# A change to a kernel

A Trainium2 kernel in raw Bass. Each change is traced through the code before it is run; then its result is given, and at the end why.

## The inputs

From the reference program:

~~~python
kernel_name = 'mk_prb_d1_jaxref_r8_28bbe6'
~~~

The reference program's inputs, by name, type and shape:

~~~text
L0_attn_x: float32 [4, 512, 256]
L0_attn_wq: float32 [256, 256]
L0_attn_wk: float32 [256, 256]
L0_attn_wv: float32 [256, 256]
L0_attn_wo: float32 [256, 256]
L0_ffn_gate_w: float32 [64, 256]
L0_ffn_w_gate: float32 [64, 256, 176]
L0_ffn_w_up: float32 [64, 256, 176]
L0_ffn_w_down: float32 [64, 176, 256]
L0_ffn_sw_gate: float32 [256, 352]
L0_ffn_sw_up: float32 [256, 352]
L0_ffn_sw_down: float32 [352, 256]
~~~

## The kernel

This version passes the check below. Parts that the changes do not touch are left out, as marked.

~~~python
from contextlib import ExitStack
import concourse.bass as bass
from concourse import mybir
ALU = mybir.AluOpType
ACT = mybir.ActivationFunctionType
AX = mybir.AxisListType
F32 = mybir.dt.float32
BF16 = mybir.dt.bfloat16
U32 = mybir.dt.uint32
P = 128
B, S, D = 4, 512, 256
T = B * S
NC = T // P
CB = S // P
H, DK = 16, 16
HB = P // DK
E, TOPK, CAP, I = 64, 6, 32, 176
IH = I // 2
IS = 2 * I
EG = P // CAP
NG = E // EG
NU = B * 2
NA = 2 * NU
NT = 6
KQ = NT * DK
KM = KQ + 3
EPS = 1e-5
BIG = 3.0e38
SM = [(0, 128), (128, 128), (256, 96)]
NDV = 2 + 3 * EG
C_ID, C_COS, C_SIN, C_BASE, C_OWN, C_PERM, C_TRI, C_M1, C_M2, C_IDS, C_END = (
    0, 128, 640, 1152, 1216, 1220, 1348, 1476, 1604, 1732, 1764)
def score_fills():
    first = [(qc, h, n) for qc, n in ((0, 4), (1, 2), (2, 1), (3, 1)) for h in range(0, 4, n)]
    second = [(kc, h, n) for kc, n in ((0, 1), (1, 1), (2, 2), (3, 4)) for h in range(0, 4, n)]
    return first, second
FIRST, SECOND = score_fills()
NF = len(FIRST)
PT_OFF = [0, 4 * 512, 4 * (512 + 384), 4 * (512 + 384 + 256)]
PT_W = 4 * (512 + 384 + 256 + 128)
MAX_Q = ((0, 1, 2), (3, 4, 5), (6, 7, 8), (9, 10))
EXP_Q = ((), (0, 1, 2), (3, 4, 5, 6), (7, 8, 9, 10))
def schedule():
    out = [("wT", i) for i in range(5)]
    for c in range(NC):
        out.append(("xT", c))
        if c == CB:
            out.append(("proj", 0))
        if c == 2 * CB:
            out.append(("proj", 1))
        if c >= 1:
            out.append(("lg", c - 1))
    out += [("lg", NC - 1), ("route", 0)]
    out += [("att", (0, q)) for q in range(4)] + [("pos", 0), ("pos", 1), ("weights", 0)]
    out += [("oh", 0), ("oh", 1), ("mT", 0)]
    out += [("att", (1, q)) for q in range(4)]
    out += [("oh", 2), ("mT", 1), ("oh", 3), ("disp", 0), ("wperm", 0), ("slots", 0), ("proj", 2), ("V", 0)]
    for s in range(2, NA + 3):
        experts = []
        for g in (2 * (s - 2), 2 * (s - 2) + 1):
            experts.append([("xg", g), ("gu", g), ("aT", g), ("dn", g)] if g < NG else [])
        fill = []
        if s % 2 == 0 and 4 <= s and s // 2 + 1 < NU:
            fill.append(("proj", s // 2 + 1))
        if s % 4 == 1 and s < NA:
            fill.append(("V", s // 4))
        if 3 <= s < NA + 2 and s % 4 != 2:
            fill.append(("sh", ((s - 3) // 4, (s - 3) % 4)))
        if s >= 6 and s % 4 == 2:
            fill += [("fin", s - 6 + i) for i in range(CB)]
        if s < NA + 2:
            for q in range(4):
                out.append(("att", (s, q)))
                out += experts[0][q:q + 1]
        if s >= 3 and s % 2 == 1 and s < NA + 2:
            out.append(("norm", (s - 3) // 2))
        if s < NA:
            out += fill[:1] + [("mT", s)]
            fill = fill[1:]
        while experts[1] or fill:
            out += experts[1][:1] + fill[:1]
            experts[1], fill = experts[1][1:], fill[1:]
        if 11 <= s < 19:
            out += [("comb", 2 * (s - 11)), ("comb", 2 * (s - 11) + 1)]
        if 13 <= s < 18:
            out += [("store", 2 * (s - 13)), ("store", 2 * (s - 13) + 1)]
    out += [("store", c) for c in range(10, NC)]
    return out
SCHED = schedule()
RING = {"wT": (1, "act"), "xT": (1, "act"), "lg": (1, "act"), "pos": (1, "dve"), "wperm": (1, "act"),
        "proj": (4, "dve"), "V": (2, "act"), "mT": (1, "act"), "xg": (1, "act"), "gu": (1, "dve"),
        "aT": (1, "act"), "dn": (1, "act"), "sh": (2, "dve"), "fin": (1, "dve")}
EARLY_BANKS = 5
def ring_counts():
    fill, emptied, banks, before, count, last = {}, [], [], [], {"act": 0, "dve": 0}, {}
    early = True
    for stage in SCHED:
        early = early and stage[0] != "att"
        if stage[0] in RING:
            fill[stage] = len(emptied)
            k, engine = RING[stage[0]]
            for _ in range(k):
                n = len(emptied)
                count[engine] += 1
                emptied.append((engine, count[engine]))
                banks.append(n % (EARLY_BANKS if early else 2))
                before.append(last.get(banks[n]))
                last[banks[n]] = n
    return fill, emptied, banks, before
FILL, EMPTIED, BANKS, BEFORE = ring_counts()
LAST_EARLY = FILL[("pos", 0)] - 1
def program(nc, x, wq, wk, wv, wo, gate_w, w_gate, w_up, w_down, sw_gate, sw_up, sw_down, const, out):
    xn_rows = nc.dram_tensor("xn_rows", (T, D), F32, kind="Internal").ap()
    y_rows = nc.dram_tensor("y_rows", (1 + E * CAP, D), F32, kind="Internal").ap()
    parts_d = nc.dram_tensor("parts_d", (2, 2, 3, DK, HB, S), BF16, kind="Internal").ap()
    with ExitStack() as ctx:
        def sb(name, shape, dt=F32):
            return ctx.enter_context(nc.sbuf_tensor(name, shape, dt))
        def bank(name):
            return ctx.enter_context(nc.psum_tensor(name, [P, 512], F32))
        def sem(name):
            return ctx.enter_context(nc.semaphore(name))
        cst = sb("cst", [P, C_END])
        cstb = sb("cstb", [P, C_END - C_TRI], BF16)
# ... lines 125 to 134 left out
        acc = sb("acc", [P, NC, D])
# ... lines 136 to 141 left out
        newton = sb("newton", [P, B, CB])
        def carver(region):
            at = [0]
            def carve(n, dt=F32):
                lo = at[0]
                at[0] += n if dt == F32 else n // 2
                return region[:, lo:at[0]] if dt == F32 else region[:, lo:at[0]].bitcast(dt)
            return carve
        probs = sb("probs", [P, PT_W])
        att_mem = sb("att_mem", [P, CB * H * 32 + 2 * S + 3 * S])
        carve = carver(att_mem)
        vhat = carve(CB * H * 32).rearrange("p (c h w) -> p c h w", c=CB, h=H)
        aT = carve(2 * S).rearrange("p (k t) -> p k t", k=2)
        hT = carve(3 * S).rearrange("p (m t) -> p m t", m=3)
        carve = carver(att_mem)
        valid = carve(NC * E).rearrange("p (c e) -> p c e", c=NC)
        key = carve(NC * E).rearrange("p (c e) -> p c e", c=NC)
        pos1 = carve(NC * E, BF16).rearrange("p (c e) -> p c e", c=NC)
        disp = carve(NC * NG * NDV, BF16).rearrange("p (c g n) -> p c g n", c=NC, g=NG)
        carve = carver(att_mem)
        xn = carve(NC * D).rearrange("p (c d) -> p c d", c=NC)
        wgu_mem = sb("wgu_mem", [P, 2 * 2 * EG * 2 * I])
        carve = carver(wgu_mem)
        L = carve(NC * (E + 2)).rearrange("p (c e) -> p c e", c=NC)
        Lrep = carve(NC * (E + 2)).rearrange("p (c e) -> p c e", c=NC)
        mask = carve(NC * E, BF16).rearrange("p (c e) -> p c e", c=NC)
        cum = carve(NC * E, BF16).rearrange("p (c e) -> p c e", c=NC)
        ex = carve(NC * E).rearrange("p (c e) -> p c e", c=NC)
        carve = carver(wgu_mem)
        wraw = carve(8 * D).rearrange("p (w o d) -> p w o d", w=4, o=2)
        top8 = sb("top8", [P, NC, 8])
        negtop = sb("negtop", [P, NC])
        exsum = sb("exsum", [P, NC])
        rsum = sb("rsum", [P, NC])
        slot8 = sb("slot8", [P, NC, 8])
        slotu = sb("slotu", [P, NC, 8], U32)
        got = sb("got", [P, NG, NDV])
        tokf = sb("tokf", [P, NG])
        toku = sb("toku", [P, NG], U32)
        w3 = sb("w3", [P, NG, EG])
        wgot = sb("wgot", [P, NG])
        wslot = sb("wslot", [P, NG])
        xg = sb("xg", [P, 4, D])
        xgT = sb("xgT", [P, 2, 2, P])
        wgu = wgu_mem[:, :].rearrange("p (a g e k i) -> p a g e k i", a=2, g=2, e=EG, k=2)
        wdn = sb("wdn", [P, 2, EG, 2, D])
        onehot = wdn[:, :, :, :, :].rearrange("p a e k d -> p (a e k d)").bitcast(BF16).rearrange(
            "p (n k e) -> p n k e", k=CAP, e=EG)
        th = sb("th", [P, I])
        ga = sb("ga", [P, I])
        hx = sb("hx", [P, I])
        hxT = sb("hxT", [IH, 2, P])
        ys = sb("ys", [P, 2, D])
        zrow = sb("zrow", [1, D])
        tsh = sb("tsh", [P, S])
        gsh = sb("gsh", [P, S])
        rots = sb("rots", [P, 2, 2, S])
        rot1, rot2 = rots[:, 0, :, :], rots[:, 1, :, :]
        parts = sb("parts", [P, 2, 3, S], BF16)
# ... lines 201 to 209 left out
        ysum = wdn_flat[:, 2 * TOPK * D:(2 * TOPK + 1) * D]
        pmax = [bank(f"pmax{i}") for i in range(2)]
        psc = [bank(f"psc{i}") for i in range(2)]
        pO = bank("pO")
        pD = bank("pD")
        ring = [bank(f"ring{i}") for i in range(2)] + psc + [pO]
        c_in = sem("c_in"); w_in = sem("w_in"); sw_in = sem("sw_in")
        x_in = [sem(f"x_in{b}") for b in range(B)]
        xn_out = sem("xn_out")
        const_b = sem("const_b"); pool_set = sem("pool_set"); rotw = sem("rotw")
        var_ready = sem("var_ready"); std_ready = sem("std_ready")
        xn_ready = sem("xn_ready")
        ring_full = sem("ring_full"); act_emptied = sem("act_emptied"); dve_emptied = sem("dve_emptied")
        mask_ready = sem("mask_ready"); negtop_ready = sem("negtop_ready"); ex_ready = sem("ex_ready")
        cum_ready = sem("cum_ready"); onehot_ready = sem("onehot_ready"); onehot_used = sem("onehot_used")
        weights_ready = sem("weights_ready"); got_ready = sem("got_ready")
        slots_ready = sem("slots_ready"); tok_ready = sem("tok_ready")
        xg_in = [sem(f"xg_in{i}") for i in range(4)]
        wgu_in = [sem(f"wgu_in{i}") for i in range(2)]
        wdn_in = [sem(f"wdn_in{i}") for i in range(2)]
        tanh_ready = sem("tanh_ready"); hx_ready = sem("hx_ready")
        y_out = [sem(f"y_out{i}") for i in range(2)]
        z_out = sem("z_out")
        tsh_ready = sem("tsh_ready")
        rot_ready = sem("rot_ready"); parts_ready = sem("parts_ready")
        parts_out = sem("parts_out")
        qk_in = [sem(f"qk_in{i}") for i in range(2)]
        max_full = sem("max_full"); max_emptied = sem("max_emptied"); mp_ready = sem("mp_ready")
# ... lines 238 to 243 left out
        def emptied(eng, stage, k=None):
            n = FILL[stage] + (RING[stage[0]][0] - 1 if k is None else k)
            engine, count = EMPTIED[n]
            eng.wait_ge(act_emptied if engine == "act" else dve_emptied, count)
        def filled(eng, stage, k=0):
            n = FILL[stage] + k
            eng.wait_ge(ring_full, n + 1)
            return ring[BANKS[n]]
        order = {}
        for kind, arg in SCHED:
            order[(kind, arg)] = sum(1 for k2, _ in order if k2 == kind)
        ident = cst[:, C_ID:C_ID + P]
        tri = cstb[:, 0:P]
        mask_qk = cstb[:, P:2 * P]
        mask_kq = cstb[:, 2 * P:3 * P]
        ids = cstb[:, 3 * P:3 * P + 2 * NC].rearrange("p (c t) -> p c t", t=2)
        cosT = cst[:, C_COS:C_COS + S]
        sinT = cst[:, C_SIN:C_SIN + S]
        x_v = x.rearrange("b (c p) d -> b p c d", p=P)
        xn_v = xn_rows.rearrange("(b c p) d -> b p c d", p=P, c=CB)
        out_v = out.rearrange("b (c p) d -> b c p d", p=P)
        def acc_count(c, kind):
            n = 0
            for k2, a2 in SCHED:
                if k2 in ("fin", "comb"):
                    n += 1
                    if k2 == kind and a2 == c:
                        return n
        block = ctx.enter_context(nc.Block())
        @block.sync
        def _(sp):
            sp.dma_start(cst[:, :], const).then_inc(c_in, 16)
            for i, w in enumerate((wq, wk, wv, wo)):
                sp.dma_start(wraw[:, i, :, :], w.rearrange("(o p) d -> p o d", p=P)).then_inc(w_in, 16)
            sp.dma_start(graw[:, :], gate_w).then_inc(w_in, 16)
            for b in range(B):
                sp.dma_start(acc[:, CB * b:CB * b + CB, :], x_v[b]).then_inc(x_in[b], 16)
            sp.dma_start(swg[:, :, :], sw_gate.rearrange("(p k) i -> p k i", k=2)).then_inc(sw_in, 16)
            sp.dma_start(swu[:, :, :], sw_up.rearrange("(p k) i -> p k i", k=2)).then_inc(sw_in, 16)
            for m, (m0, mw) in enumerate(SM):
                sp.dma_start(swd[0:mw, m, :], sw_down[m0:m0 + mw, :]).then_inc(sw_in, 16)
            def load_experts(G):
                buf = G % 2
                if G >= 2:
                    emptied(sp, ("gu", G - 2))
                elif G == 0:
                    sp.wait_ge(weights_ready, 1)
                for i, w in enumerate((w_gate, w_up)):
                    sp.dma_start(wgu[:, buf, i, :, :, :].rearrange("p e k i -> p e (k i)"),
                                 w[EG * G:EG * G + EG].rearrange("e (p k) i -> p e (k i)", k=2)
                                 ).then_inc(wgu_in[buf], 16)
                if G >= 2:
                    emptied(sp, ("dn", G - 2))
                else:
                    sp.wait_ge(onehot_used, 4)
                sp.dma_start(wdn[0:IH, buf, :, :, :].rearrange("p e k d -> p e (k d)"),
                             w_down[EG * G:EG * G + EG].rearrange("e (p k) d -> p e (k d)", k=2)
                             ).then_inc(wdn_in[buf], 16)
            for kind, a in SCHED:
                if kind == "xT" and a % CB == 0:
                    b = a // CB
                    sp.wait_ge(xn_ready, CB * (b + 1))
                    sp.dma_start(xn_v[b], xn[:, CB * b:CB * b + CB, :]).then_inc(xn_out, 16)
                elif kind == "disp":
                    load_experts(0)
                    load_experts(1)
                    sp.wait_ge(pool_set, 1)
                    sp.dma_start(y_rows[0:1, :], zrow[:, :]).then_inc(z_out, 16)
                elif kind == "proj":
                    buf = a % 2
                    sp.wait_ge(parts_ready, a + 1)
                    if a >= 2:
                        sp.wait_ge(qk_in[buf], 9 * 16 * (a // 2))
                    for i in range(2):
                        for t in range(3):
                            sp.dma_start(parts_d[buf, i, t].rearrange("d h n -> h d n"),
                                         parts[:, i, t, :]).then_inc(parts_out, 16)
                    sp.wait_ge(parts_out, 6 * 16 * (a + 1))
                    if a >= 2:
                        sp.wait_ge(sc_full, NF * (2 * a - 2))
                    for t, src in enumerate((0, 0, 0, 1, 1, 2)):
                        sp.dma_start(q6[DK * t:DK * t + DK, buf, :, :], parts_d[buf, 0, src]
                                     ).then_inc(qk_in[buf], 16)
                    for t0, n in ((0, 3), (3, 2), (5, 1)):
                        sp.dma_start(k6[DK * t0:DK * (t0 + n), buf, :, :],
                                     parts_d[buf, 1, 0:n].rearrange("t d h n -> (t d) h n")
                                     ).then_inc(qk_in[buf], 16)
                elif kind == "dn":
                    emptied(sp, ("dn", a))
                    sp.dma_start(y_rows[1 + P * a:1 + P * a + P, :], ys[:, a % 2, :]).then_inc(y_out[a % 2], 16)
                    if a + 2 < NG:
                        load_experts(a + 2)
                elif kind == "store":
                    sp.wait_ge(acc_done, max(acc_count(a, "fin"), acc_count(a, "comb")))
                    sp.dma_start(out_v[a // CB, a % CB], acc[:, a, :]).then_inc(out_done, 16)
            sp.wait_ge(out_done, 16 * NC)
        @block.gpsimd
        def _(pool):
            links = [0]
            def link(ins):
                links[0] += 1
                ins.then_inc(pool_chain, 1)
                pool.wait_ge(pool_chain, links[0])
            nc.gpsimd.memset(zrow[:, :], 0.0).then_inc(pool_set, 1)
            nc.gpsimd.memset(onesb[:, :], 1.0).then_inc(pool_set, 1)
# ... lines 349 to 352 left out
            nc.gpsimd.memset(L[:, :, E:E + 2], BIG).then_inc(pool_set, 1)
            pool.wait_ge(pool_set, 5)
            nc.gpsimd.memset(k6[KQ:P, :, :, :], 1.0).then_inc(pool_set, 1)
            pool.wait_ge(pool_set, 6)
            nc.gpsimd.memset(cum[:, 0, :], 0.0).then_inc(pool_set, 1)
            def gather_tokens(G):
                if G >= 4:
                    emptied(pool, ("xg", G - 4))
                pool.indirect_dma_start(out=xg[:, G % 4, :], out_offset=None, in_=xn_rows,
                                        in_offset=bass.IndirectOffsetOnAxis(ap=toku[:, G:G + 1], axis=0)
                                        ).then_inc(xg_in[G % 4], 16)
            for kind, a in SCHED:
                if kind == "xT" and a == 1:
                    for i in range(2):
                        emptied(pool, ("wT", i))
                        for o in range(2):
                            nc.gpsimd.tensor_copy(wR[:, i, :, o::2], wT[:, i, :, 1 - o::2]).then_inc(rotw, 1)
                elif kind == "proj":
                    for i in range(2):
                        pool.wait_ge(rot_ready, 4 * a + 2 * i + 2)
                        if a >= 1 and i == 0:
                            pool.wait_ge(parts_out, 6 * 16 * a)
                        link(nc.gpsimd.tensor_add(rot1[:, i, :], rot1[:, i, :], rot2[:, i, :]))
                        link(nc.gpsimd.tensor_copy(parts[:, i, 0, :], rot1[:, i, :]))
# ... lines 377 to 380 left out
                                                       ALU.subtract)
                        if i == 0:
                            link(last)
                    last.then_inc(parts_ready, 1)
                elif kind == "disp":
                    pool.wait_ge(tok_ready, 1)
                    pool.wait_ge(xn_out, 16 * B)
                    for G in range(4):
                        gather_tokens(G)
                elif kind == "slots":
                    pool.wait_ge(onehot_used, 4)
                    pool.wait_ge(slots_ready, 1)
                    nc.gpsimd.memset(vhat[:, :, :, :], 0.0).then_inc(pool_set, 1)
                elif kind == "xg" and a + 4 < NG:
                    gather_tokens(a + 4)
                elif kind == "comb":
                    if a == 0:
                        pool.wait_ge(slots_ready, 1)
                        pool.wait_ge(z_out, 16)
                        for i in range(2):
                            pool.wait_ge(y_out[i], 16 * (NG // 2))
                    if a >= 2:
                        pool.wait_ge(gb_used, a - 1)
                    for k in range(TOPK):
                        pool.indirect_dma_start(out=gb[:, a % 2, k, :], out_offset=None, in_=y_rows,
                                                in_offset=bass.IndirectOffsetOnAxis(
                                                    ap=slotu[:, a, k:k + 1], axis=0)
                                                ).then_inc(gb_in[a % 2], 16)
        @block.scalar
        def _(act):
            act.wait_ge(c_in, 16)
            nc.scalar.activation(cstb[:, :], cst[:, C_TRI:C_END], ACT.Copy).then_inc(const_b, 1)
            nc.scalar.activation(identb[:, :], ident, ACT.Copy).then_inc(const_b, 1)
            tanhs = 0
            for kind, a in SCHED:
                if kind == "wT":
                    r = filled(act, (kind, a))
                    if a < 4:
                        nc.scalar.activation(wT[:, a, :, :].rearrange("p k d -> p (k d)"), r[:, :],
                                             ACT.Copy).then_inc(act_emptied, 1)
                    else:
                        nc.scalar.activation(gT[:, :, :].rearrange("p k e -> p (k e)"), r[:, 0:2 * E],
                                             ACT.Copy).then_inc(act_emptied, 1)
                elif kind == "xT":
                    if a == 0:
                        act.wait_ge(var_ready, B)
                        nc.scalar.activation(std[:, :, :], vareps[:, :, :], ACT.Sqrt).then_inc(std_ready, 1)
                    r = filled(act, (kind, a))
                    nc.scalar.activation(xnT[:, :, P * a:P * a + P],
                                         r[:, 0:2 * P].rearrange("p (k t) -> p k t", k=2),
                                         ACT.Copy).then_inc(act_emptied, 1)
                elif kind == "lg":
                    r = filled(act, (kind, a))
                    nc.scalar.activation(L[:, a, 0:E], r[:, 0:E], ACT.Copy).then_inc(act_emptied, 1)
                elif kind == "pos" and a == 0:
                    act.wait_ge(negtop_ready, 1)
                    emptied(act, ("lg", NC - 1))
                    for c in range(NC):
                        nc.scalar.activation(ex[:, c, :], L[:, c, 0:E], ACT.Exp, bias=negtop[:, c:c + 1],
                                             accum_out=exsum[:, c:c + 1]).then_inc(ex_ready, 1)
                elif kind == "V":
                    if a == 0:
                        act.wait_ge(pool_set, 8)
                    else:
                        act.wait_ge(pv_done, CB * 4 * a)
                    for i in range(2):
                        r = filled(act, (kind, a), i)[:, :].rearrange("p (c h2 e d) -> p c h2 e d", c=2, e=2, d=DK)
                        vv = vhat[:, 2 * i:2 * i + 2, :, :].rearrange("p c (h2 e) w -> p c h2 e w", e=2)
                        for cc in range(2):
                            for e in range(2):
                                last = nc.scalar.activation(vv[:, cc, :, e, DK * e:DK * e + DK],
                                                            r[:, cc, :, e, :], ACT.Copy)
                        last.then_inc(act_emptied, 1)
                elif kind == "mT":
                    if a >= 2:
                        act.wait_ge(m_in[a % 2], 48 * (a // 2))
                    r = filled(act, (kind, a))
                    nc.scalar.activation(mrow[:, a % 2, :], r[:, :].bitcast(BF16)[0:12, 0:S],
                                         ACT.Copy).then_inc(act_emptied, 1)
                    emptied(act, (kind, a))
                    for t in range(3):
# ... lines 462 to 474 left out
                elif kind == "xg":
# ... lines 476 to 478 left out
                    nc.scalar.activation(xgT[:, a % 2, :, :].rearrange("p k t -> p (k t)"), r[:, 0:2 * P],
                                         ACT.Copy).then_inc(act_emptied, 1)
                elif kind == "gu":
                    r = filled(act, (kind, a))
# ... lines 483 to 485 left out
                elif kind == "aT":
                    r = filled(act, (kind, a))
                    nc.scalar.activation(hxT[:, :, :].rearrange("p k t -> p (k t)"), r[0:IH, 0:2 * P],
                                         ACT.Copy).then_inc(act_emptied, 1)
                elif kind == "wperm":
                    r = filled(act, (kind, a))
                    nc.scalar.activation(wslot[:, :], r[:, 0:NG], ACT.Copy).then_inc(act_emptied, 1)
                elif kind == "dn":
                    r = filled(act, (kind, a))
# ... lines 495 to 509 left out
        def _(dve):
            links = [0]
            def link(ins):
                links[0] += 1
                ins.then_inc(dve_chain, 1)
                dve.wait_ge(dve_chain, links[0])
            def variances(b):
                dve.wait_ge(x_in[b], 16)
                for c in range(CB):
                    last = nc.vector.bn_stats(st6[:, b, c, :], acc[:, CB * b + c, :])
                link(last)
                for c in range(CB):
                    last = nc.vector.bn_aggr(mv[:, b, c, :], st6[:, b, c, :])
                link(last)
                nc.vector.tensor_scalar(vareps[:, b, :], mv[:, b, :, 1], EPS, None, ALU.add).then_inc(var_ready, 1)
            shs = 0
            for kind, a in SCHED:
                if kind == "xT" and a == 0:
# ... lines 528 to 535 left out
                    for c in range(NC):
                        nc.vector.tensor_scalar(xn[:, c, :], acc[:, c, :], mv[:, c // CB, c % CB, 0:1],
                                                rstd[:, c // CB, c % CB:c % CB + 1], ALU.subtract, ALU.mult
                                                ).then_inc(xn_ready, 1)
                elif kind == "route":
                    emptied(dve, ("lg", NC - 1))
                    dve.wait_ge(pool_set, 7)
                    for c in range(NC):
# ... lines 544 to 546 left out
                    for c in range(NC):
                        last = nc.vector.match_replace(Lrep[:, c, :], top8[:, c, :], L[:, c, :], -BIG)
                    link(last)
                    nc.vector.tensor_tensor(mask[:, :, :], L[:, :, 0:E], Lrep[:, :, 0:E], ALU.is_gt
                                            ).then_inc(mask_ready, 1)
                    dve.wait_ge(mask_ready, 1)
                    for c in range(1, NC):
                        nc.vector.tensor_tensor(cum[:, c, :], cum[:, c - 1, :], mask[:, c - 1, :], ALU.add
                                                ).then_inc(cum_ready, 1)
                        dve.wait_ge(cum_ready, c)
                elif kind == "pos":
                    if a == 0:
                        dve.wait_ge(xn_out, 16 * B)
                        emptied(dve, ("xT", NC - 1))
                    r = filled(dve, (kind, a))[:, :].rearrange("p (c e) -> p c e", e=E)
                    cs = slice(8 * a, 8 * a + 8)
                    base = cst[:, C_BASE:C_BASE + E].rearrange("p (o e) -> p o e", o=1).broadcast_to([P, 8, E])
                    link(nc.vector.scalar_tensor_tensor(valid[:, cs, :], r, float(CAP), mask[:, cs, :],
                                                        ALU.is_lt, ALU.mult))
                    nc.vector.tensor_tensor(key[:, cs, :], r, base, ALU.add)
                    nc.vector.scalar_tensor_tensor(pos1[:, cs, :], r, 1.0, valid[:, cs, :],
                                                   ALU.add, ALU.mult).then_inc(dve_emptied, 1)
                    emptied(dve, (kind, a))
                    link(nc.vector.tensor_tensor(key[:, cs, :], key[:, cs, :], valid[:, cs, :], ALU.mult))
                elif kind == "weights":
                    dve.wait_ge(ex_ready, NC)
                    link(nc.vector.reciprocal(rsum[:, :], exsum[:, :]))
                    rb = rsum[:, :].rearrange("p (c o) -> p c o", o=1).broadcast_to([P, NC, E])
                    link(nc.vector.tensor_tensor(ex[:, :, :], ex[:, :, :], rb, ALU.mult))
                    exg = ex[:, :, :].rearrange("p c (g e) -> p (c g) e", e=EG)
                    dg = disp[:, :, :, :].rearrange("p c g n -> p (c g) n")
                    part = [dg[:, :, 2 + EG * t:2 + EG * t + EG] for t in range(3)]
                    link(nc.vector.tensor_copy(part[0], exg))
                    link(nc.vector.tensor_tensor(exg, exg, part[0], ALU.subtract))
                    link(nc.vector.tensor_copy(part[1], exg))
                    link(nc.vector.tensor_tensor(part[2], exg, part[1], ALU.subtract))
                    idb = ids.rearrange("p c (o t) -> p c o t", o=1).broadcast_to([P, NC, NG, 2])
                    dve.wait_ge(const_b, 1)
                    nc.vector.tensor_copy(disp[:, :, :, 0:2], idb).then_inc(weights_ready, 1)
                elif kind == "oh":
                    if a >= 1:
                        dve.wait_ge(onehot_used, a)
                    src = pos1[:, 4 * a:4 * a + 4, :].rearrange("p c (g e) -> p (c g) e", e=EG)
                    for k in range(CAP):
                        last = nc.vector.tensor_scalar(onehot[:, :, k, :], src, float(k + 1), None, ALU.is_equal)
                    last.then_inc(onehot_ready, 1)
                elif kind == "disp":
                    dve.wait_ge(onehot_used, 4)
                    link(nc.vector.tensor_copy(got[:, :, :].rearrange("p g n -> p (g n)"), pD[:, 0:NG * NDV]))
                    link(nc.vector.scalar_tensor_tensor(tokf[:, :], got[:, :, 0], float(P), got[:, :, 1],
                                                        ALU.mult, ALU.add))
                    nc.vector.tensor_copy(toku[:, :], tokf[:, :]).then_inc(tok_ready, 1)
                    link(nc.vector.tensor_tensor(w3[:, :, :], got[:, :, 2:2 + EG], got[:, :, 2 + EG:2 + 2 * EG], ALU.add))
                    link(nc.vector.tensor_tensor(w3[:, :, :], w3[:, :, :], got[:, :, 2 + 2 * EG:NDV], ALU.add))
                    own = cst[:, C_OWN:C_OWN + EG].rearrange("p (o e) -> p o e", o=1).broadcast_to([P, NG, EG])
                    link(nc.vector.tensor_tensor(w3[:, :, :], w3[:, :, :], own, ALU.mult))
                    nc.vector.tensor_reduce(wgot[:, :], w3[:, :, :], AX.X, ALU.add).then_inc(tok_ready, 1)
                elif kind == "slots":
                    for c in range(NC):
                        last = nc.vector.max(slot8[:, c, :], key[:, c, :])
                    link(last)
                    nc.vector.tensor_copy(slotu[:, :, :], slot8[:, :, :]).then_inc(slots_ready, 1)
                elif kind == "proj":
                    if a == 0:
                        dve.wait_ge(c_in, 16)
                    for i in range(2):
                        if a >= 1 and i == 0:
# ... lines 614 to 688 left out
        def _(pe):
            def wait_emptied(n):
                engine, count = EMPTIED[n]
                pe.wait_ge(act_emptied if engine == "act" else dve_emptied, count)
            def claim(stage, k=0):
                n = FILL[stage] + k
                if BEFORE[n] is not None:
                    wait_emptied(BEFORE[n])
                return ring[BANKS[n]]
# ... lines 698 to 725 left out
            def values_begin(g):
                u = g // 2
                emptied(pe, ("V", u // 2))
                if g % 2 == 0 and u >= 1:
                    pe.wait_ge(norm_done, u)
            def values(g, kc, which):
                u, hg = g // 2, g % 2
                w = S - P * kc
                for n in which:
                    j = n % 4
                    if n == 0:
                        pe.wait_ge(exp_done, NF * g + max(i for i in range(NF) if SECOND[i][0] == kc) + 1)
                    v = vhat[:, kc, HB * (u % 2) + 2 * j + hg, :] if n < 4 else onehat[:, hg, :]
                    dst = pO if n < 4 else pD
                    o = PT_OFF[kc] + w * j
                    last = nc.tensor.matmul(dst[32 * j:32 * j + 32, P * kc:S], v, probs[:, o:o + w],
                                            start=(hg == 0 and kc == 0), stop=(hg == 1 and kc == CB - 1),
                                            skip_group_check=True)
                    if n == 7:
                        last.then_inc(pv_done, 1)
            pe.wait_ge(c_in, 16)
            pe.wait_ge(w_in, 5 * 16)
            for kind, a in SCHED:
                if kind == "wT":
                    r = claim((kind, a))
                    for k in range(2):
                        if a == 4:
                            last = nc.tensor.transpose(r[:, E * k:E * k + E], graw[:, k::2], ident[0:E, 0:E])
                            continue
                        for o in range(2):
                            src = wraw[:, a, o, k::2] if a < 3 else wraw[:, a, o, P * k:P * k + P]
                            last = nc.tensor.transpose(r[:, D * k + P * o:D * k + P * o + P], src, ident)
                    last.then_inc(ring_full, 1)
                elif kind == "xT":
                    r = claim((kind, a))
                    pe.wait_ge(xn_ready, a + 1)
# ... lines 762 to 771 left out
                elif kind == "pos":
                    r = claim((kind, a))
                    pe.wait_ge(const_b, 2)
                    pe.wait_ge(pool_set, 2)
                    pe.wait_ge(cum_ready, NC - 1)
# ... lines 777 to 781 left out
                elif kind == "oh":
                    pe.wait_ge(weights_ready, 1)
                    pe.wait_ge(onehot_ready, a + 1)
                    for c in range(4 * a, 4 * a + 4):
                        for G in range(NG):
                            last = nc.tensor.matmul(
                                pD[:, NDV * G:NDV * G + NDV],
                                onehot[:, (c % 4) * NG + G, :, :].rearrange("p k e -> p (k e)"), disp[:, c, G, :],
                                start=(c == 0 and G == 0), stop=(c == NC - 1), skip_group_check=True)
                    last.then_inc(onehot_used, 1)
                elif kind == "wperm":
                    r = claim((kind, a))
# ... lines 794 to 817 left out
                elif kind == "sh":
                    b, m = a
                    m0, mw = SM[m]
                    pe.wait_ge(sw_in, 5 * 16)
                    for i, w in enumerate((swg, swu)):
                        r = claim((kind, a), i)
# ... lines 824 to 918 left out
_INS = ["L0_attn_x", "L0_attn_wq", "L0_attn_wk", "L0_attn_wv", "L0_attn_wo", "L0_ffn_gate_w", "L0_ffn_w_gate",
        "L0_ffn_w_up", "L0_ffn_w_down", "L0_ffn_sw_gate", "L0_ffn_sw_up", "L0_ffn_sw_down"]
def kernel(**inputs):
# ... lines 922 to 926 left out
    for name in _INS + ["const"]:
        a = constants(_np) if name == "const" else _np.ascontiguousarray(inputs[name])
        arrays[f"in_{name}"] = a
        args.append(nc.dram_tensor(f"in_{name}", a.shape, F32, kind="ExternalInput").ap())
    out = nc.dram_tensor("out0", (B, S, D), F32, kind="ExternalOutput").ap()
# ... lines 932 to 935 left out
~~~

## The check

Each version is built for the chip and then run in the instruction-level simulator with its race detector on. The run must end, and the outputs must be finite and agree with the reference within bounds. A version can fail by a data race, a semaphore race, a deadlock, NaN or inf, wrong values, a read of memory that it has not written, or a refusal by the build. The simulator fills memory that was never written with NaN and refuses most reads of bytes that still belong to an earlier tile.

## Change 1, to the kernel above

~~~diff
--- before.py
+++ after.py
@@ -44,17 +44,14 @@
     out = [("wT", i) for i in range(5)]
     for c in range(NC):
         out.append(("xT", c))
-        if c == CB:
-            out.append(("proj", 0))
-        if c == 2 * CB:
-            out.append(("proj", 1))
         if c >= 1:
             out.append(("lg", c - 1))
-    out += [("lg", NC - 1), ("route", 0)]
-    out += [("att", (0, q)) for q in range(4)] + [("pos", 0), ("pos", 1), ("weights", 0)]
-    out += [("oh", 0), ("oh", 1), ("mT", 0)]
-    out += [("att", (1, q)) for q in range(4)]
-    out += [("oh", 2), ("mT", 1), ("oh", 3), ("disp", 0), ("wperm", 0), ("slots", 0), ("proj", 2), ("V", 0)]
+    out += [("lg", NC - 1), ("route", 0), ("proj", 0), ("qk", 0), ("V", 0), ("pos", 0), ("pos", 1), ("proj", 1),
+            ("qk", 1), ("weights", 0)]
+    out += [("sh", (0, 0)), ("att", (0, 0)), ("att", (0, 1)), ("oh", 0), ("att", (0, 2)), ("att", (0, 3)),
+            ("oh", 1), ("sh", (0, 1)), ("mT", 0),
+            ("att", (1, 0)), ("oh", 2), ("att", (1, 1)), ("att", (1, 2)), ("att", (1, 3)), ("sh", (0, 2)), ("mT", 1),
+            ("oh", 3), ("disp", 0), ("proj", 2), ("wperm", 0), ("slots", 0)]
     for s in range(2, NA + 3):
         experts = []
         for g in (2 * (s - 2), 2 * (s - 2) + 1):
@@ -64,13 +61,15 @@
             fill.append(("proj", s // 2 + 1))
         if s % 4 == 1 and s < NA:
             fill.append(("V", s // 4))
-        if 3 <= s < NA + 2 and s % 4 != 2:
+        if 6 < s < NA + 2 and s % 4 != 2:
             fill.append(("sh", ((s - 3) // 4, (s - 3) % 4)))
         if s >= 6 and s % 4 == 2:
             fill += [("fin", s - 6 + i) for i in range(CB)]
         if s < NA + 2:
             for q in range(4):
                 out.append(("att", (s, q)))
+                if s == 2 and q == 3:
+                    out.append(("qk", 2))
                 out += experts[0][q:q + 1]
         if s >= 3 and s % 2 == 1 and s < NA + 2:
             out.append(("norm", (s - 3) // 2))
@@ -80,11 +79,14 @@
         while experts[1] or fill:
             out += experts[1][:1] + fill[:1]
             experts[1], fill = experts[1][1:], fill[1:]
-        if 11 <= s < 19:
-            out += [("comb", 2 * (s - 11)), ("comb", 2 * (s - 11) + 1)]
-        if 13 <= s < 18:
-            out += [("store", 2 * (s - 13)), ("store", 2 * (s - 13) + 1)]
-    out += [("store", c) for c in range(10, NC)]
+        if s % 2 == 0 and 4 <= s and s // 2 + 1 < NU:
+            out.append(("qk", s // 2 + 1))
+        if 10 <= s:
+            c = 2 * (s - 10)
+            out += [("comb", c - 2), ("comb", c - 1)] if 0 < c <= NC else []
+            out += [("gather", c), ("gather", c + 1)] if c < NC else []
+            out += [("store", c - 4), ("store", c - 3)] if 4 <= c < 16 else []
+    out += [("store", c) for c in range(12, NC)]
     return out
 SCHED = schedule()
 RING = {"wT": (1, "act"), "xT": (1, "act"), "lg": (1, "act"), "pos": (1, "dve"), "wperm": (1, "act"),
@@ -154,19 +156,17 @@
         aT = carve(2 * S).rearrange("p (k t) -> p k t", k=2)
         hT = carve(3 * S).rearrange("p (m t) -> p m t", m=3)
         carve = carver(att_mem)
-        valid = carve(NC * E).rearrange("p (c e) -> p c e", c=NC)
-        key = carve(NC * E).rearrange("p (c e) -> p c e", c=NC)
-        pos1 = carve(NC * E, BF16).rearrange("p (c e) -> p c e", c=NC)
-        disp = carve(NC * NG * NDV, BF16).rearrange("p (c g n) -> p c g n", c=NC, g=NG)
-        carve = carver(att_mem)
         xn = carve(NC * D).rearrange("p (c d) -> p c d", c=NC)
         wgu_mem = sb("wgu_mem", [P, 2 * 2 * EG * 2 * I])
         carve = carver(wgu_mem)
         L = carve(NC * (E + 2)).rearrange("p (c e) -> p c e", c=NC)
+        key = L[:, :, 0:E]
         Lrep = carve(NC * (E + 2)).rearrange("p (c e) -> p c e", c=NC)
+        valid = Lrep[:, :, 0:E]
         mask = carve(NC * E, BF16).rearrange("p (c e) -> p c e", c=NC)
         cum = carve(NC * E, BF16).rearrange("p (c e) -> p c e", c=NC)
         ex = carve(NC * E).rearrange("p (c e) -> p c e", c=NC)
+        pos1 = carve(NC * E, BF16).rearrange("p (c e) -> p c e", c=NC)
         carve = carver(wgu_mem)
         wraw = carve(8 * D).rearrange("p (w o d) -> p w o d", w=4, o=2)
         top8 = sb("top8", [P, NC, 8])
@@ -181,8 +181,13 @@
         w3 = sb("w3", [P, NG, EG])
         wgot = sb("wgot", [P, NG])
         wslot = sb("wslot", [P, NG])
-        xg = sb("xg", [P, 4, D])
-        xgT = sb("xgT", [P, 2, 2, P])
+        exp_mem = sb("exp_mem", [P, 4 * D + 4 * P + 2 * D])
+        carve = carver(exp_mem)
+        xg = carve(4 * D).rearrange("p (a d) -> p a d", a=4)
+        xgT = carve(4 * P).rearrange("p (a k t) -> p a k t", a=2, k=2)
+        ys = carve(2 * D).rearrange("p (a d) -> p a d", a=2)
+        carve = carver(exp_mem)
+        disp = carve(NC * NG * NDV, BF16).rearrange("p (c g n) -> p c g n", c=NC, g=NG)
         wgu = wgu_mem[:, :].rearrange("p (a g e k i) -> p a g e k i", a=2, g=2, e=EG, k=2)
         wdn = sb("wdn", [P, 2, EG, 2, D])
         onehot = wdn[:, :, :, :, :].rearrange("p a e k d -> p (a e k d)").bitcast(BF16).rearrange(
@@ -191,7 +196,6 @@
         ga = sb("ga", [P, I])
         hx = sb("hx", [P, I])
         hxT = sb("hxT", [IH, 2, P])
-        ys = sb("ys", [P, 2, D])
         zrow = sb("zrow", [1, D])
         tsh = sb("tsh", [P, S])
         gsh = sb("gsh", [P, S])
@@ -213,7 +217,7 @@
         pO = bank("pO")
         pD = bank("pD")
         ring = [bank(f"ring{i}") for i in range(2)] + psc + [pO]
-        c_in = sem("c_in"); w_in = sem("w_in"); sw_in = sem("sw_in")
+        id_in = sem("id_in"); c_in = sem("c_in"); w_in = sem("w_in"); sw_in = sem("sw_in")
         x_in = [sem(f"x_in{b}") for b in range(B)]
         xn_out = sem("xn_out")
         const_b = sem("const_b"); pool_set = sem("pool_set"); rotw = sem("rotw")
@@ -272,12 +276,14 @@
         block = ctx.enter_context(nc.Block())
         @block.sync
         def _(sp):
-            sp.dma_start(cst[:, :], const).then_inc(c_in, 16)
+            sp.dma_start(acc[:, 0:CB, :], x_v[0]).then_inc(x_in[0], 16)
+            sp.dma_start(cst[:, 0:C_COS], const[:, 0:C_COS]).then_inc(id_in, 16)
             for i, w in enumerate((wq, wk, wv, wo)):
                 sp.dma_start(wraw[:, i, :, :], w.rearrange("(o p) d -> p o d", p=P)).then_inc(w_in, 16)
             sp.dma_start(graw[:, :], gate_w).then_inc(w_in, 16)
-            for b in range(B):
+            for b in range(1, B):
                 sp.dma_start(acc[:, CB * b:CB * b + CB, :], x_v[b]).then_inc(x_in[b], 16)
+            sp.dma_start(cst[:, C_COS:C_END], const[:, C_COS:C_END]).then_inc(c_in, 16)
             sp.dma_start(swg[:, :, :], sw_gate.rearrange("(p k) i -> p k i", k=2)).then_inc(sw_in, 16)
             sp.dma_start(swu[:, :, :], sw_up.rearrange("(p k) i -> p k i", k=2)).then_inc(sw_in, 16)
             for m, (m0, mw) in enumerate(SM):
@@ -287,7 +293,8 @@
                 if G >= 2:
                     emptied(sp, ("gu", G - 2))
                 elif G == 0:
-                    sp.wait_ge(weights_ready, 1)
+                    sp.wait_ge(slots_ready, 1)
+                    sp.wait_ge(onehot_ready, 4)
                 for i, w in enumerate((w_gate, w_up)):
                     sp.dma_start(wgu[:, buf, i, :, :, :].rearrange("p e k i -> p e (k i)"),
                                  w[EG * G:EG * G + EG].rearrange("e (p k) i -> p e (k i)", k=2)
@@ -304,7 +311,7 @@
                     b = a // CB
                     sp.wait_ge(xn_ready, CB * (b + 1))
                     sp.dma_start(xn_v[b], xn[:, CB * b:CB * b + CB, :]).then_inc(xn_out, 16)
-                elif kind == "disp":
+                elif kind == "slots":
                     load_experts(0)
                     load_experts(1)
                     sp.wait_ge(pool_set, 1)
@@ -318,6 +325,8 @@
                         for t in range(3):
                             sp.dma_start(parts_d[buf, i, t].rearrange("d h n -> h d n"),
                                          parts[:, i, t, :]).then_inc(parts_out, 16)
+                elif kind == "qk":
+                    buf = a % 2
                     sp.wait_ge(parts_out, 6 * 16 * (a + 1))
                     if a >= 2:
                         sp.wait_ge(sc_full, NF * (2 * a - 2))
@@ -384,16 +393,16 @@
                     last.then_inc(parts_ready, 1)
                 elif kind == "disp":
                     pool.wait_ge(tok_ready, 1)
-                    pool.wait_ge(xn_out, 16 * B)
+                    pool.wait_ge(onehot_used, 4)
                     for G in range(4):
                         gather_tokens(G)
-                elif kind == "slots":
-                    pool.wait_ge(onehot_used, 4)
-                    pool.wait_ge(slots_ready, 1)
+                elif kind == "xT" and a == NC - 1:
+                    pool.wait_ge(xn_out, 16 * B)
+                    emptied(pool, (kind, a))
                     nc.gpsimd.memset(vhat[:, :, :, :], 0.0).then_inc(pool_set, 1)
                 elif kind == "xg" and a + 4 < NG:
                     gather_tokens(a + 4)
-                elif kind == "comb":
+                elif kind == "gather":
                     if a == 0:
                         pool.wait_ge(slots_ready, 1)
                         pool.wait_ge(z_out, 16)
@@ -408,8 +417,7 @@
                                                 ).then_inc(gb_in[a % 2], 16)
         @block.scalar
         def _(act):
-            act.wait_ge(c_in, 16)
-            nc.scalar.activation(cstb[:, :], cst[:, C_TRI:C_END], ACT.Copy).then_inc(const_b, 1)
+            act.wait_ge(id_in, 16)
             nc.scalar.activation(identb[:, :], ident, ACT.Copy).then_inc(const_b, 1)
             tanhs = 0
             for kind, a in SCHED:
@@ -432,7 +440,10 @@
                 elif kind == "lg":
                     r = filled(act, (kind, a))
                     nc.scalar.activation(L[:, a, 0:E], r[:, 0:E], ACT.Copy).then_inc(act_emptied, 1)
-                elif kind == "pos" and a == 0:
+                elif kind == "proj" and a == 0:
+                    act.wait_ge(c_in, 16)
+                    nc.scalar.activation(cstb[:, :], cst[:, C_TRI:C_END], ACT.Copy).then_inc(const_b, 1)
+                elif kind == "route":
                     act.wait_ge(negtop_ready, 1)
                     emptied(act, ("lg", NC - 1))
                     for c in range(NC):
@@ -556,8 +567,8 @@
                         dve.wait_ge(cum_ready, c)
                 elif kind == "pos":
                     if a == 0:
-                        dve.wait_ge(xn_out, 16 * B)
-                        emptied(dve, ("xT", NC - 1))
+                        dve.wait_ge(ex_ready, NC)
+                        dve.wait_ge(c_in, 16)
                     r = filled(dve, (kind, a))[:, :].rearrange("p (c e) -> p c e", e=E)
                     cs = slice(8 * a, 8 * a + 8)
                     base = cst[:, C_BASE:C_BASE + E].rearrange("p (o e) -> p o e", o=1).broadcast_to([P, 8, E])
@@ -569,7 +580,6 @@
                     emptied(dve, (kind, a))
                     link(nc.vector.tensor_tensor(key[:, cs, :], key[:, cs, :], valid[:, cs, :], ALU.mult))
                 elif kind == "weights":
-                    dve.wait_ge(ex_ready, NC)
                     link(nc.vector.reciprocal(rsum[:, :], exsum[:, :]))
                     rb = rsum[:, :].rearrange("p (c o) -> p c o", o=1).broadcast_to([P, NC, E])
                     link(nc.vector.tensor_tensor(ex[:, :, :], ex[:, :, :], rb, ALU.mult))
@@ -581,7 +591,7 @@
                     link(nc.vector.tensor_copy(part[1], exg))
                     link(nc.vector.tensor_tensor(part[2], exg, part[1], ALU.subtract))
                     idb = ids.rearrange("p c (o t) -> p c o t", o=1).broadcast_to([P, NC, NG, 2])
-                    dve.wait_ge(const_b, 1)
+                    dve.wait_ge(const_b, 2)
                     nc.vector.tensor_copy(disp[:, :, :, 0:2], idb).then_inc(weights_ready, 1)
                 elif kind == "oh":
                     if a >= 1:
@@ -743,7 +753,7 @@
                                             skip_group_check=True)
                     if n == 7:
                         last.then_inc(pv_done, 1)
-            pe.wait_ge(c_in, 16)
+            pe.wait_ge(id_in, 16)
             pe.wait_ge(w_in, 5 * 16)
             for kind, a in SCHED:
                 if kind == "wT":
~~~

### Trace

**Step 1. The hunks, in order.**
- Schedule: `proj 0/1` move behind `route`; new kinds `qk` and `gather`; `V 0`, `pos` and `sh (0,*)` come earlier; `oh`, `proj 2` and `store` move.
- Memory: `key`, `valid` become views of `L`, `Lrep`; `pos1` goes into `wgu_mem`; `disp`, `xg`, `xgT`, `ys` share `exp_mem`.
- Semaphores: new `id_in`; the constant load splits into columns 0:128 and the rest.
- SP: x block 0 goes first; the expert load moves to `slots` with waits on `slots_ready` and `onehot_ready` 4; `proj` splits at `qk`.
- Pool: `disp` waits `onehot_used` 4; the `vhat` memset moves to `xT 15`; row gathers move to `gather`.
- ACT: `cstb` is cast at `proj 0`, exponentials at `route`.
- DVE: the waits at `pos`, `weights` change. PE: waits `id_in`.

**Step 2. Sizes.** With NG=16, NDV=14, `disp` takes 16·16·14/2 = 1792 words of `exp_mem` (1024+512+512 = 2048). `wgu_mem` has 5632 words: L 0..1056, Lrep ..2112, mask ..2624, cum ..3136, ex ..4160, pos1 ..4672. All fit. The removed `xg`, `xgT`, `ys` were also 2048 words, so nothing grows.

**Step 3. Does `key` overwrite L too early?** ACT reads `L[:, c, 0:E]` for the exponentials. DVE writes `key` at `pos 0` after `dve.wait_ge(ex_ready, NC)`, 16 increments. DVE's own reads of L and Lrep finish before `dve.wait_ge(mask_ready, 1)`. PE's `pos` reads mask and cum, not L. Both aliases hold. The same `ex_ready` wait covers `exsum` and `ex` in `weights`, which is later on DVE.

**Step 4. Can expert weights land on live routing data?** `load_experts(0)` waits `slots_ready` 1, set after `max` has read `key`, and `onehot_ready` 4, set after the last read of `pos1`. `ex` was finished in `weights`, earlier on DVE. `load_experts(1)` is issued after those waits on SP. `wdn` still needs `onehot_used` 4.

**Step 5. `disp` against `xg`, `xgT`, `ys`.** The last readers of `disp` are the PE matmuls of `oh 3`. Pool waits `onehot_used` 4 before gather 0. `xgT` and `ys` are written from PE results that depend on gathered `xg`. The lost `xn_out` wait sits earlier on Pool, at `xT 15`, with value 64.

**Step 6. `att_mem`.** `xn` covers words 0..4096: vhat (2048), aT (1024) and 1024 words of hT. The memset waits `xn_out` 64 and `emptied(pool, (kind, a))` for xT 15, so DMA and PE reads are over. It is still the eighth `pool_set` increment; ACT's `V 0` waits 8. Could the earlier `sh (0,0)` write hT over a block still being stored? Fill numbers: wT 0–4, xT and lg 5–36, proj 0 37–40, V 0 41–42, pos 43–44, proj 1 45–48, sh 49–50. With five banks, fill 46 reuses bank 1 of fill 41, so PE waits until ACT has emptied V 0, hence on the memset and `xn_out`. `sh` follows on PE, and its DVE consumer follows that.

**Step 7. `LAST_EARLY` is now stale.** It is `FILL[("pos", 0)] - 1` = 42, while early fills run to 50. Fills 47, 48 and 49 lie in psc0, psc1 and pO. Can attention write these before DVE empties them? The att lines and scores_for_exp are left out. `EXP_Q[0]` is empty, and `mT 0` follows `att (0,*)`: scores for the exponential need the maxima row of `mT`. DVE produces those maxima after draining proj 1 and sh (0,0) in its strict FIFO, and `mp_ready`, `mT` and `m_in` carry that onwards. The maximum pass has its own `pmax` banks. That dependency covers the gap, though the inference rests partly on the unseen body. From fill 51 the ring uses banks 0 and 1, and `before` is computed from the real schedule.

**Step 8. pD.** `oh 0..3` accumulate there, and `values` also writes there. `oh 2` and `oh 3` now surround parts of `att (1,*)`. The old order already had att (1,*) between `oh 1` and `oh 2`, and `norm (s-3)//2` after att s places the values of group s-2 in att s. Values of group 0 thus come in att (2,*), behind `disp` and `wperm`. `wperm` needs `wgot`, produced after DVE read pD; its own wait line is left out, but its position between them is kept.

**Step 9. SP order.** SP runs proj 0, qk 0, proj 1, qk 1, proj 2, slots, qk 2. The `parts_out` waits are 96, 192, 288, each equal to all increments issued by then. proj 2 waits `qk_in[0]` 144 = 9·16 from qk 0; proj 4 waits 288 from qk 0 and qk 2. qk 2 waits `sc_full` 2·NF after att (2,3), by when groups 0 and 1 are scored; qk 3 waits 4·NF at the end of s=4. Group 4 first needs qk 2 at s=4. Pool reaches proj 2 after `disp`, whose tokens need only oh 3. No cycle appears.

**Step 10. Constants.** `const_b` 1 is now identb and 2 is cstb. DVE waits 2 before `ids`. PE waits 2 at `pos`, now before the first att, so `tri` and both masks are ready whichever count att waits for; `C_PERM` follows through ACT's `c_in` wait. DVE waits `c_in` at proj 0 and pos. `ident` needs only `id_in`. The two constant DMAs touch disjoint columns.

**Step 11. Gather and comb.** s=10 (c=0): gather 0,1. s=11: comb 0,1, gather 2,3. s=12: comb 2,3, gather 4,5, store 0,1. s=17: comb 12,13, gather 14,15, store 10,11. s=18: comb 14,15, then stores 12–15. Gather 2 waits `gb_used` 1, given by comb 0, which precedes it. Experts end at s=9, and gather 0 waits both `y_out` at 128, so gb does not meet live `wdn`. `fin` for 8–11 is at s=14, before store 8 at s=16; `acc_count` follows the real order.

**Step 12. sh.** (0,0), (0,1), (0,2) occur once each; the loop restarts at s=7 with (1,0), after fin 0–3 at s=6. The tanh and tsh counters walk SCHED, in partly unseen lines.

**Step 13. Weighing.** Every traced access has a closing line. The riskiest is reuse of psc and pO under the stale `LAST_EARLY`, closed by DVE draining the early fills before the maxima that `mT` needs. Next is `key` over `L`, closed by `dve.wait_ge(ex_ready, NC)`. The forecast is a pass, with the doubt on the omitted attention and sh lines.

Verdict before the run: it passes the check (chance of passing: 80 in 100).

### Result

The version passed the check.

## Why change 1 passed

A near version deadlocked:

~~~text
DeadlockException: Deadlock detected!
simulate(): machine quiescent with 6 timeline(s) still parked — deadlock:
  Core 0: PE waits for SP, SP waits for PE.
  Core 0: PE is stuck at I-4042 (EventSemaphore, just before kernel.py:869): wgu_in0 (Sem132) is 0 and must be >= 32. SP I-131 (DMACopy, kernel.py:294) would add 16, but comes 10 instructions after I-120, where SP is stuck; 15 more instructions would add to it.
  Core 0: SP is stuck at I-120 (DMACopy, kernel.py:327): sc_full (Sem152) is 14 and must be >= 22. PE I-4059 (Matmult, kernel.py:727) would add 1, but comes 14 instructions after I-4042, where PE is stuck; 161 more instructions would add to it.
[cut]
~~~

From that version to this one:

~~~diff
--- before.py
+++ after.py
@@ -47,5 +47,6 @@
         if c >= 1:
             out.append(("lg", c - 1))
-    out += [("lg", NC - 1), ("proj", 0), ("route", 0), ("V", 0), ("pos", 0), ("pos", 1), ("proj", 1), ("weights", 0)]
+    out += [("lg", NC - 1), ("route", 0), ("proj", 0), ("qk", 0), ("V", 0), ("pos", 0), ("pos", 1), ("proj", 1),
+            ("qk", 1), ("weights", 0)]
     out += [("sh", (0, 0)), ("att", (0, 0)), ("att", (0, 1)), ("oh", 0), ("att", (0, 2)), ("att", (0, 3)),
             ("oh", 1), ("sh", (0, 1)), ("mT", 0),
@@ -68,4 +69,6 @@
             for q in range(4):
                 out.append(("att", (s, q)))
+                if s == 2 and q == 3:
+                    out.append(("qk", 2))
                 out += experts[0][q:q + 1]
         if s >= 3 and s % 2 == 1 and s < NA + 2:
@@ -77,4 +80,6 @@
             out += experts[1][:1] + fill[:1]
             experts[1], fill = experts[1][1:], fill[1:]
+        if s % 2 == 0 and 4 <= s and s // 2 + 1 < NU:
+            out.append(("qk", s // 2 + 1))
         if 10 <= s:
             c = 2 * (s - 10)
@@ -321,4 +326,6 @@
                             sp.dma_start(parts_d[buf, i, t].rearrange("d h n -> h d n"),
                                          parts[:, i, t, :]).then_inc(parts_out, 16)
+                elif kind == "qk":
+                    buf = a % 2
                     sp.wait_ge(parts_out, 6 * 16 * (a + 1))
                     if a >= 2:
~~~

The easiest place to break is the `q6`/`k6` reload for `proj` 2. SP must hold it until `sp.wait_ge(sc_full, NF * (2 * a - 2))`, with `NF` 11, so 22. SP also issues the expert loads, in program order.

In the near version that wait sat inside `proj` 2, ahead of `load_experts(0)`. SP stuck at I-120 with `sc_full` 14 of 22, and the weight DMA I-131 came 10 instructions later. PE stuck at I-4042 on `wgu_in0`, 0 of 32, and its next `sc_full` increment, I-4059, came 14 instructions after. The 14 fits 11 scores of group 0 plus three of group 1: `EXP_Q` gives none at q 0 and three at q 1, and `gu` 0 follows `("att", (2, 1))`. The remaining eight need `att` (2,2) and (2,3), behind `gu` 0.

Here `elif kind == "qk":` holds the `parts_out` and `sc_full` waits with the reloads. `if s == 2 and q == 3: out.append(("qk", 2))` puts them after `slots` on SP, so both expert loads are issued first. PE passes `gu` 0 and reaches 22; `dn` 0 comes after `qk` 2. Later ones sit at the end of stage s, after its `att` stages. The rule, that a wait stops everything behind it on its queue, is shown by the message and the code.

On a chip. No chip run of this version is shown, and a pass in the simulator leaves that open.

The trace in hindsight. The forecast was right. Step 9 decided it: it gives the SP order "proj 2, slots, qk 2" and puts 2·NF after `att` (2,3). It never names the PE wait on `wgu_in` at `gu` 0, which makes that order necessary. Recounted: NF 11, `parts_out` 96, 192 and 288, `qk_in` 144 and 288, fills 37 to 50, `wgu_mem` 4672 of 5632 words. Steps 7, 8 and 12 rested partly on left-out attention, `wperm` and sh lines; the pass settles those doubts for the simulator only.

To carry over. When loads for several consumers share one issuing queue, place each wait on a consumer's progress, then check which loads queued behind it that same consumer needs before it can reach the awaited count.
